# Rescheduling the attention-output evacuation and the key-transpose evacuation inside each group slot, on the Scalar and Vector engines

A Trainium2 kernel in raw Bass, reviewed for correctness before it was run.

## The reference

~~~python
import numpy as np
import jax
import jax.numpy as jnp
def _softmax(x, axis=-1):
    return jax.nn.softmax(x, axis=axis)
def _gelu(x):
    return jax.nn.gelu(x, approximate=True)
def _silu(x):
    return jax.nn.silu(x)
def _sigmoid(x):
    return jax.nn.sigmoid(x)
def _layernorm(x, axis=-1, eps=1e-05):
    m = jnp.mean(x, axis=axis, keepdims=True)
    v = jnp.var(x, axis=axis, keepdims=True)
    return (x - m) / jnp.sqrt(v + eps)
def _scatter_add(tgt, idx, src, axis=0):
    return tgt.at[idx].add(src)
def _segment_sum(src, seg, n):
    return jax.ops.segment_sum(src, seg, n)
kernel_name = 'mk_xattn_ffn_d1_seqx_r8_e18c1c'
def setup_inputs(seed: int=0):
    np.random.seed(seed)
    _w = jnp.asarray
    def _rec_inputs():
        import jax
        import jax.numpy as jnp
        _rk = jax.random.key(seed)
        x = -0.0005207 + 1.001 * jax.random.normal(jax.random.fold_in(_rk, 1), (8, 128, 256), jnp.float32)
        _lenS = 128 - jax.random.randint(jax.random.fold_in(_rk, 7), (8,), 0, max(1, 128 // 4) + 1, jnp.int32)
        _lenS2 = 128 - jax.random.randint(jax.random.fold_in(_rk, 8), (8,), 0, max(1, 128 // 4) + 1, jnp.int32)
        _ctx_2048P = jax.random.normal(jax.random.fold_in(_rk, 11), (8, 16, 256), jnp.float32)
        _ctx_2048c = jax.random.dirichlet(jax.random.fold_in(_rk, 511), 0.3 * jnp.ones((16,), jnp.float32), (8, 128))
        _ctx_2048t = jnp.einsum('bsk,bkd->bsd', _ctx_2048c, _ctx_2048P)
        _ctx_2048t = _ctx_2048t * jax.lax.rsqrt(jnp.mean(jnp.square(_ctx_2048t)) + 1e-12) * 0.953939
        ctx_2048 = 2.81802e-05 + 1.00001 * (_ctx_2048t + 0.3 * jax.random.normal(jax.random.fold_in(_rk, 611), (8, 128, 256), jnp.float32))
        pos_BxS2 = jnp.broadcast_to(jnp.arange(128, dtype=jnp.int32), (8, 128))
        itok_BxS_4096_4607 = jax.random.randint(jax.random.fold_in(_rk, 13), (8, 128), 512, 576, jnp.int32)
        return (x, ctx_2048, pos_BxS2, itok_BxS_4096_4607)
    x, ctx_2048, pos_BxS2, itok_BxS_4096_4607 = _rec_inputs()
    def _L0_xattn_setup():
        import jax, jax.numpy as jnp
        import numpy as np
        B, CTX, DRAFT, D = (2, 512, 64, 256)
        H, KVH, HD = (16, 4, 128)
        N_REP = H // KVH
        EPS = 1e-06
        THETA = 10000.0
        SCALE = 1.0 / np.sqrt(HD).astype(np.float32)
        def _rms_norm(x, w):
            v = jnp.mean(jnp.square(x.astype(jnp.float32)), axis=-1, keepdims=True)
            return (w * (x.astype(jnp.float32) * jax.lax.rsqrt(v + EPS))).astype(x.dtype)
        def _rotate_half(x):
            x1, x2 = jnp.split(x, 2, axis=-1)
            return jnp.concatenate((-x2, x1), axis=-1)
        def _rope(x, pos):
            inv_freq = 1.0 / THETA ** (jnp.arange(0, HD, 2, dtype=jnp.float32) / HD)
            freqs = pos.astype(jnp.float32)[:, None, :, None] * inv_freq
            emb = jnp.concatenate((freqs, freqs), axis=-1)
            return x * jnp.cos(emb) + _rotate_half(x) * jnp.sin(emb)
        key = jax.random.key(seed)
        ks = jax.random.split(key, 6)
        return {'draft_hidden': jax.random.normal(ks[0], (B, DRAFT, D), jnp.float32), 'context_hidden': jax.random.normal(ks[1], (B, CTX, D), jnp.float32), 'Wq': jax.random.normal(ks[2], (H * HD, D), jnp.float32) * 0.02, 'Wk': jax.random.normal(ks[3], (KVH * HD, D), jnp.float32) * 0.02, 'Wv': jax.random.normal(ks[4], (KVH * HD, D), jnp.float32) * 0.02, 'Wo': jax.random.normal(ks[5], (D, H * HD), jnp.float32) * 0.02, 'q_norm_w': jnp.ones((HD,), jnp.float32), 'k_norm_w': jnp.ones((HD,), jnp.float32), 'context_position_ids': jnp.broadcast_to(jnp.arange(CTX, dtype=jnp.int32), (B, CTX)), 'draft_position_ids': jnp.broadcast_to(CTX + jnp.arange(DRAFT, dtype=jnp.int32), (B, DRAFT))}
    _L0_xattn_all = _L0_xattn_setup()
    _L0_xattn_in = {k: v for k, v in _L0_xattn_all.items() if k in ('Wq', 'Wk', 'Wv', 'Wo', 'q_norm_w', 'k_norm_w')}
    del _L0_xattn_all
    def _L0_ffn_setup():
        import jax, jax.numpy as jnp
        import numpy as np
        H = 256
        E = 8
        K = 2
        I = 16
        key = jax.random.key(seed)
        k1, k2, k3, k4 = jax.random.split(key, 4)
        B, T = (2, 512)
        x = jax.random.normal(k1, (B, T, H), dtype=jnp.float32)
        router_w = jax.random.normal(k2, (E, H), dtype=jnp.float32) / np.sqrt(H)
        down_w = jax.random.normal(k3, (E, I, H), dtype=jnp.float32) / np.sqrt(H)
        up_w = jax.random.normal(k4, (E, H, I), dtype=jnp.float32) / np.sqrt(I)
        return {'x': x, 'router_w': router_w, 'down_w': down_w, 'up_w': up_w}
    _L0_ffn_all = _L0_ffn_setup()
    _L0_ffn_in = {k: v for k, v in _L0_ffn_all.items() if k in ('router_w', 'down_w', 'up_w')}
    del _L0_ffn_all
    return {'x': x, 'ctx_2048': ctx_2048, 'pos_BxS2': pos_BxS2, 'itok_BxS_4096_4607': itok_BxS_4096_4607, 'L0_xattn_Wq': _L0_xattn_in['Wq'], 'L0_xattn_Wk': _L0_xattn_in['Wk'], 'L0_xattn_Wv': _L0_xattn_in['Wv'], 'L0_xattn_Wo': _L0_xattn_in['Wo'], 'L0_xattn_q_norm_w': _L0_xattn_in['q_norm_w'], 'L0_xattn_k_norm_w': _L0_xattn_in['k_norm_w'], 'L0_ffn_router_w': _L0_ffn_in['router_w'], 'L0_ffn_down_w': _L0_ffn_in['down_w'], 'L0_ffn_up_w': _L0_ffn_in['up_w']}
def reference(x, ctx_2048, pos_BxS2, itok_BxS_4096_4607, L0_xattn_Wq, L0_xattn_Wk, L0_xattn_Wv, L0_xattn_Wo, L0_xattn_q_norm_w, L0_xattn_k_norm_w, L0_ffn_router_w, L0_ffn_down_w, L0_ffn_up_w):
    import jax
    import jax.numpy as jnp
    def _L0_xattn_ref(draft_hidden, context_hidden, Wq, Wk, Wv, Wo, q_norm_w, k_norm_w, context_position_ids, draft_position_ids):
        import jax, jax.numpy as jnp
        import numpy as np
        B, CTX, DRAFT, D = (2, 512, 64, 256)
        H, KVH, HD = (16, 4, 128)
        N_REP = H // KVH
        EPS = 1e-06
        THETA = 10000.0
        SCALE = 1.0 / np.sqrt(HD).astype(np.float32)
        def _rms_norm(x, w):
            v = jnp.mean(jnp.square(x.astype(jnp.float32)), axis=-1, keepdims=True)
            return (w * (x.astype(jnp.float32) * jax.lax.rsqrt(v + EPS))).astype(x.dtype)
        def _rotate_half(x):
            x1, x2 = jnp.split(x, 2, axis=-1)
            return jnp.concatenate((-x2, x1), axis=-1)
        def _rope(x, pos):
            inv_freq = 1.0 / THETA ** (jnp.arange(0, HD, 2, dtype=jnp.float32) / HD)
            freqs = pos.astype(jnp.float32)[:, None, :, None] * inv_freq
            emb = jnp.concatenate((freqs, freqs), axis=-1)
            return x * jnp.cos(emb) + _rotate_half(x) * jnp.sin(emb)
        bsz, draft_len, _ = draft_hidden.shape
        ctx_len = context_hidden.shape[1]
        total_len = ctx_len + draft_len
        q = (draft_hidden @ Wq.T).reshape(bsz, draft_len, H, HD)
        q = _rms_norm(q, q_norm_w).transpose(0, 2, 1, 3)
        kv_in = jnp.concatenate([context_hidden, draft_hidden], axis=1)
        k = (kv_in @ Wk.T).reshape(bsz, total_len, KVH, HD)
        v = (kv_in @ Wv.T).reshape(bsz, total_len, KVH, HD).transpose(0, 2, 1, 3)
        k = _rms_norm(k, k_norm_w).transpose(0, 2, 1, 3)
        full_position_ids = jnp.concatenate([context_position_ids, draft_position_ids], axis=1)
        q = _rope(q, draft_position_ids)
        k = _rope(k, full_position_ids)
        k = jnp.repeat(k, N_REP, axis=1)
        v = jnp.repeat(v, N_REP, axis=1)
        scores = jnp.einsum('bhqd,bhkd->bhqk', q, k) * SCALE
        probs = jax.nn.softmax(scores, axis=-1)
        attn = jnp.einsum('bhqk,bhkd->bhqd', probs, v)
        attn = attn.transpose(0, 2, 1, 3).reshape(bsz, draft_len, H * HD)
        return attn @ Wo.T
    def _L0_ffn_ref(x, router_w, down_w, up_w):
        import jax, jax.numpy as jnp
        import numpy as np
        H = 256
        E = 8
        K = 2
        I = 16
        logits = jnp.einsum('bth,eh->bte', x, router_w)
        weights = jax.nn.softmax(logits, axis=-1)
        top_w, top_idx = jax.lax.top_k(weights, K)
        topk_mask = jnp.sum(jax.nn.one_hot(top_idx, E, dtype=x.dtype), axis=-2)
        gate = weights * topk_mask
        h = jnp.einsum('bth,eih->beti', x, down_w)
        a = jax.nn.silu(h)
        expert_out = jnp.einsum('beti,ehi->beth', a, up_w)
        out = jnp.einsum('beth,bte->bth', expert_out, gate)
        return out
    x = x + _L0_xattn_ref(_layernorm(x, axis=-1), ctx_2048, L0_xattn_Wq, L0_xattn_Wk, L0_xattn_Wv, L0_xattn_Wo, L0_xattn_q_norm_w, L0_xattn_k_norm_w, pos_BxS2, itok_BxS_4096_4607)
    x = x + _L0_ffn_ref(_layernorm(x, axis=-1), L0_ffn_router_w, L0_ffn_down_w, L0_ffn_up_w)
    return x
_drawn_inputs = setup_inputs
def setup_inputs(seed=0):
    import zlib
    import numpy as np
    out = dict(_drawn_inputs(seed))
    spreads = {'L0_xattn_q_norm_w': (1.0, 0.6), 'L0_xattn_k_norm_w': (1.0, 0.6)}
    factors = {}
    for name, (base, spread) in spreads.items():
        noise = np.random.default_rng([zlib.crc32(name.encode()), seed]).standard_normal(out[name].shape)
        drawn = base * np.exp(spread * noise) if base else spread * noise
        out[name] = jnp.asarray(drawn.astype(out[name].dtype))
    for name, factor in factors.items():
        out[name] = (out[name] * factor).astype(out[name].dtype)
    return out
~~~

## The kernel before

This version passed the check below.

Parts that the change does not touch are left out, as marked.

~~~python
import math
from contextlib import ExitStack
import concourse.bass as bass
from concourse import mybir
F32 = mybir.dt.float32
F32R = mybir.dt.float32r
I32 = mybir.dt.int32
ALU = mybir.AluOpType
ACT = mybir.ActivationFunctionType
AX = mybir.AxisListType
B, S, D = 8, 128, 256
HEADS, KV, HD = 16, 4, 128
REP = HEADS // KV
P = 128
DT = D // P
HALF = HD // 2
NE, NI = 8, 16
EI = NE * NI
GRP = REP * HD
KEYS = 2 * S
CH = DT * GRP
GROUPS = B * KV
RMS_EPS, LN_EPS = 1e-6, 1e-5
PAIR = 2 * KV
LOOP_FROM = PAIR + 1
LOOP_TO = GROUPS - PAIR + 1
TAIL_TO = GROUPS + KV + 1
MAGIC = 1.5 * 2.0 ** 23
TWO_PI = (6.28125, 0.0019350051879882812, 3.019916050561733e-07)
# ... lines 30 to 33 left out
def xattn_ffn(nc, x_d, ctxT_d, pos_d, w_d, norm_d, ffn_in_d, up_d, freq_d, out_d):
# ... lines 35 to 37 left out
    with ExitStack() as ctx:
        def sb(name, shape, dt=F32):
            return ctx.enter_context(nc.sbuf_tensor(name, shape, dt))
        def sem(name):
            return ctx.enter_context(nc.semaphore(name))
# ... lines 43 to 51 left out
        RAW = 5
# ... lines 53 to 106 left out
        pT_lo = sb("pT_lo", [P, 2, REP * P], F32R)
        aT_hi = sb("aT_hi", [P, REP, P], F32R)
        aT_lo = sb("aT_lo", [P, REP, P], F32R)
        x2T = sb("x2T", [P, DT, P])
        lmax = sb("lmax", [P, 1])
# ... lines 112 to 123 left out
        def bank(name):
            return ctx.enter_context(nc.psum_tensor(name, [P, 512], F32))
# ... lines 126 to 129 left out
        ps_pT = [bank("ps_pT0"), bank("ps_pT1")]
        ps_att = ps_pT[1]
        ps_o = bank("ps_o")
        s_pos, s_small, s_xln, s_ctx, s_xres, s_store = (
# ... lines 134 to 144 left out
        s_ve = sem("ln_var_eps")
        s_bn2, s_mv2, s_rstd2, s_xn2 = sem("ln2_stats"), sem("ln2_mean_var"), sem("ln2_rstd"), sem("ln2_done")
        s_ve2 = sem("ln2_var_eps")
        s_xTps, s_xThi, s_xTlo = sem("xT_in_psum"), sem("xT_hi_made"), sem("xT_lo_made")
# ... lines 149 to 163 left out
        s_pTlo = [sem("pT_lo0"), sem("pT_lo1")]
        s_att, s_ahi, s_alo = sem("att_in_psum"), sem("att_hi_made"), sem("att_lo_made")
        s_wo = sem("projected")
        s_x2 = sem("residual_added")
# ... lines 168 to 296 left out
                    tables(g, tile, k_tab[p][:, tile], 1, s_ktab, KV // 4)
            def rsqrt(var, src, dst, done_add, done, eps, cols, n_add, step):
                g_.tensor_tensor(var, src, eps[:, 0:cols], ALU.add).then_inc(done_add, step)
                pool.wait_ge(done_add, n_add)
                g_.tensor_tensor(dst, var, neg_half[:, 0:cols], ALU.pow).then_inc(done, step)
            def ln1(g):
                pool.wait_ge(s_mv, g + KV)
                rsqrt(ve[:, 0:1], mv[:, 0, 1:2], rstd[:, 0:1], s_ve, s_rstd, ln_eps, 1, g + KV, KV)
            def q_add(g):
                pool.wait_ge(s_qprod, g + 1)
                rotate(g_, qrot, qcos, qsin).then_inc(s_qrot, 1)
            def q_scale(g):
                pool.wait_ge(s_qsq, g + 1)
                rsqrt(qve[:, :], qss[:, :], qscale[:, :], s_qve, s_qscale, rms_eps, REP, g + 1, 1)
            def k_rms(u):
                pool.wait_ge(s_ksq, u)
                rsqrt(kve[:, :], kss[:, :], krs[:, :], s_kve, s_krs, rms_eps, KV, u, half)
            def k_norm(u):
                pool.wait_ge(s_kadd, u)
                pool.wait_ge(s_krs, u)
                g_.tensor_tensor(krot_n[:, :, :], krot[:, :, :],
                                 krs[:, :].unsqueeze(2).to_broadcast([P, KV, HD]), ALU.mult).then_inc(s_kn, half)
            def k_rotate(u):
                pool.wait_ge(s_kprod, u)
                rotate(g_, krot, kcos, ksin).then_inc(s_kadd, half)
            def scale_probs(g):
                pool.wait_ge(s_rec[1], g + 1)
                g_.tensor_tensor(probs[:, 2:4, :], probs[:, 2:4, :],
                                 rsums[:, 2:4].unsqueeze(2).to_broadcast([P, 2, KEYS]), ALU.mult).then_inc(s_pn_pool, 1)
            pool.wait_ge(s_posf, 1)
            pool.wait_ge(s_pos, 32)
            for ins in angles(g_, later_trig):
                link(ins)
            g_.tensor_scalar(turns(later_trig), turns(later_trig), 1.0, -MAGIC,
                             ALU.mult, ALU.add).then_inc(s_turns, 1)
            ln1(0)
            pool.wait_ge(s_norm, 16)
            link(g_.tensor_scalar(norm_w[:, 1, :, :], norm_w[:, 1, :, :], math.sqrt(HD), 1.0, ALU.mult, ALU.mult))
            link(g_.tensor_scalar(norm_sw[:, :, 0, :], norm_w[:, :, 0, :], 1.0, 1.0, ALU.mult, ALU.mult))
            link(g_.tensor_scalar(norm_sw[:, :, 1, :], norm_w[:, :, 1, :], -1.0, 1.0, ALU.mult, ALU.mult))
            pool.wait_ge(s_trig, 2)
            k_tables(0, 0)
            q_tables(0, 0)
            w_lo_pool(wQ, 2)
            k_rms(2)
            k_norm(2)
            k_rms(4)
            pool.wait_ge(s_kTps, 2)
            k_norm(4)
            q_scale(0)
            ln1(KV)
            w_lo_pool(wQ + 1, 4)
            pool.wait_ge(s_kvps, 3)
            ctx_lo(32, 2 * KV)
            k_tables(KV, 1)
            def slot(g, n):
                s, b, p = flags(n)
                if n + 1 < GROUPS:
                    q_add(g + 1)
                if n < GROUPS:
                    scale_probs(g)
                if s == 1 and 1 <= b <= B:
                    pool.wait_ge(s_mv2, g - s)
                    rsqrt(ve[:, 1:2], mv[:, 1, 1:2], rstd[:, 1:2], s_ve2, s_rstd2, ln_eps, 1, g - s, KV)
                if n + 1 < GROUPS:
                    q_scale(g + 1)
                if s < 2 and b + 1 < B:
                    k_rotate(g - s + KV + 2 * (s + 1))
                    k_rms(g - s + KV + 2 * (s + 1))
                if s == 0 and b + 1 < B:
                    k_norm(g + KV + 2)
                if s == 2 and b + 1 < B:
                    pool.wait_ge(s_kTps, g - s + KV + 2)
                    k_norm(g - s + KV + 4)
                if s == 2 and b + 2 < B:
                    ln1(g - s + 2 * KV)
                if s == 2 and b + 1 < B:
                    q_tables(g - s + KV, 1 - p)
                if n == 2:
                    pool.wait_ge(s_trig, 4)
                if s == 2 and b + 2 < B:
                    k_tables(g - s + 2 * KV, p)
                if s == 3 and b + 2 < B:
                    pool.wait_ge(s_kvps, g - s + KV + 3)
                    ctx_lo((g - s + 3 * KV) * 4, g - s + 3 * KV)
                if n in w_pool:
                    w_lo_pool(*w_pool[n])
            run_slots(pool, slot)
        @block.scalar
        def _(act):
            a_ = nc.scalar
            def copy(dst, src):
                return a_.activation(dst, src, ACT.Copy)
            def split_w(c):
                act.wait_ge(s_w[c], 16)
                copy(w_hi[:, c, :], raw(c)).then_inc(s_whi, 1)
            def ctx_hi(b16):
                act.wait_ge(s_ctx, b16)
                copy(cT_hi[:, :, :], ctx_raw[:, :, :]).then_inc(s_chi, KV)
            def x_hi(g, p):
                act.wait_ge(s_xTps, g + KV)
                copy(xT_hi[p][:, :, :].rearrange("p t n -> p (t n)"), ps_tr[:, 0:D]).then_inc(s_xThi, KV)
            def squares(ps, ss, done, inc):
                for h in range(REP):
                    head = ps[:, h * HD:(h + 1) * HD]
                    ins = a_.activation(head, head, ACT.Square,
                                        accum_out=ss[:, h:h + 1])
                ins.then_inc(done, inc)
            def q_squares(g):
                act.wait_ge(s_qprod, g + 1)
                squares(ps_q, qss, s_qsq, 1)
            def k_squares(u, ps=ps_kv):
                act.wait_ge(s_kprod, u)
                squares(ps, kss, s_ksq, 2)
            def v_high(g, p, tile, ps=ps_kv):
                act.wait_ge(s_kvps, g + 3 + tile)
                copy(v_hi[p][:, tile, :], ps[:, :]).then_inc(s_vhi, 2)
            def k_high(u, p, tile, ps=ps_tr):
                act.wait_ge(s_kTps, u)
                copy(kT_hi[p][:, :, tile * S:(tile + 1) * S],
                     ps[:, :].rearrange("p (h n) -> p h n", h=KV)).then_inc(s_kThi, 2)
            def q_high(g, ps=ps_tr):
                act.wait_ge(s_qTps, g + 1)
                copy(qT_hi[:, :, :].rearrange("p h n -> p (h n)"), ps[:, :]).then_inc(s_qThi, 1)
            def gated(g):
                act.wait_ge(s_agTps, g - KV)
                copy(agT[:, :], ps_tr[:, 0:P]).then_inc(s_agT, KV)
            def sines(cols, n):
                act.wait_ge(s_ang, n)
                a_.activation(sin_t[:, cols], ang[:, cols], ACT.Sin).then_inc(s_trig, 1)
            def cosines(cols, n):
                a_.activation(turns(cols), ang[:, cols], ACT.Abs).then_inc(s_abs, 1)
                act.wait_ge(s_abs, n)
                a_.activation(cos_t[:, cols], turns(cols), ACT.Sin, bias=half_pi[:, 0:1],
                              scale=-1.0).then_inc(s_trig, 1)
            def p_high(g, j):
                act.wait_ge(s_pTps[j], g + 1)
                copy(pT_hi[:, :, pair_cols(j)],
                     ps_pT[j][:, :].rearrange("p (t n) -> p t n", t=2)).then_inc(s_pThi[j], 1)
            act.wait_ge(s_const, 4)
            a_.activation(warm[:, 0:1], half_pi[:, :], ACT.Sin)
            ctx_hi(16)
            split_w(wK)
            sines(first_trig, 1)
            cosines(first_trig, 1)
            x_hi(0, 0)
            split_w(wQ)
            split_w(wV)
            split_w(wQ + 1)
            k_squares(2)
            split_w(wQ + 2)
            act.wait_ge(s_kve, 2)
            k_squares(4, ps_s[0])
            split_w(wO)
            act.wait_ge(s_kvps, 3)
            ctx_hi(32)
            q_squares(0)
            k_high(2, 0, 0)
            v_high(0, 0, 0)
            v_high(0, 0, 1, ps_pT[0])
            q_high(0, ps_pT[1])
            k_high(4, 0, 1, ps_o)
            sines(later_trig, 2)
            cosines(later_trig, 2)
            a_.activation(warm[:, 1:2], half_pi[:, :], ACT.Exp)
            def slot(g, n):
                s, b, p = flags(n)
                if s == 3 and 1 <= b <= B:
                    act.wait_ge(s_lmax, g - s)
                    a_.activation(lexp[:, :], ps_kv[:, 0:NE], ACT.Exp, bias=lmax[:, 0:1], accum_out=lsum[:, 0:1])
                    a_.activation(htanh[:, :, :].rearrange("p e i -> p (e i)"), ps_kv[:, NE:NE + EI], ACT.Tanh,
                                  scale=0.5).then_inc(s_lact, KV)
                if s == 2 and 1 <= b <= B:
                    act.wait_ge(s_x2Tps, g - s)
                    copy(x2T[:, :, :].rearrange("p t n -> p (t n)"), ps_tr[:, 0:D]).then_inc(s_x2T, KV)
                for h in range(REP):
                    if n < GROUPS:
                        if h % 2 == 0:
                            act.wait_ge(s_bias[h // 2], g + 1)
                        ins = a_.activation(probs[:, h, :], ps_s[h // 2][:, (h % 2) * KEYS:(h % 2 + 1) * KEYS],
                                            ACT.Exp, bias=sbias[:, h:h + 1], scale=qscale[:, h:h + 1],
                                            accum_out=psums[:, h:h + 1])
                        if h % 2:
                            ins.then_inc(s_exp[h // 2], 1)
                if s in (2, 3) and b + 1 < B:
                    k_high(g - s + KV + 2 * (s - 1), 1 - p, s - 2)
                if n == GROUPS:
                    gated(g)
                if 1 <= n <= GROUPS:
                    act.wait_ge(s_att, g)
                    copy(aT_hi[:, :, :].rearrange("p h n -> p (h n)"), ps_att[:, :]).then_inc(s_ahi, 1)
                if s == 0 and 2 <= b <= B + 1 and n != GROUPS:
                    gated(g)
                if s == 2 and b + 1 < B:
                    v_high(g - s + KV, 1 - p, 0)
                if n + 1 < GROUPS:
                    q_squares(g + 1)
                    q_high(g + 1)
                if n < GROUPS:
                    p_high(g, 0)
                if s < 2 and b + 1 < B:
                    k_squares(g - s + KV + 2 * (s + 1))
                if s == 3 and b + 1 < B:
                    v_high(g - s + KV, 1 - p, 1)
                if n < GROUPS:
                    p_high(g, 1)
                if s == 0 and b + 1 < B:
                    x_hi(g + KV, 1 - p)
                if n < len(w_late):
                    for c in w_late[n]:
                        split_w(c)
                if s == 3 and b + 2 < B:
                    act.wait_ge(s_kvps, g - s + KV + 3)
                    ctx_hi((g - s + 3 * KV) * 4)
            run_slots(act, slot)
        @block.vector
        def _(dve):
            v_ = nc.vector
            count = [0]
            def link(ins):
                count[0] += 1
                ins.then_inc(s_dve, 1)
                dve.wait_ge(s_dve, count[0])
            def low(dst, src, hi):
                return v_.tensor_tensor(dst, src, hi.bitcast(F32), ALU.subtract)
            def split_w(c, n):
                dve.wait_ge(s_whi, n)
                low(w_lo[:, c, :], raw(c), w_hi[:, c, :]).then_inc(s_wlo_dve, 1)
            def ln1(g):
                dve.wait_ge(s_xln, (g + KV) * 4)
                v_.bn_stats(bn6[:, 0, :], x_ln[:, :]).then_inc(s_bn, KV)
            def ln1_moments(g):
                v_.bn_aggr(mv[:, 0, :], bn6[:, 0, :]).then_inc(s_mv, KV)
            def ln1_apply(g):
                dve.wait_ge(s_rstd, g + KV)
                v_.tensor_scalar(xn[:, :], x_ln[:, :], mv[:, 0, 0:1], rstd[:, 0:1],
                                 ALU.subtract, ALU.mult).then_inc(s_xn, KV)
            def x_low(g, p):
                dve.wait_ge(s_xThi, g + KV)
                low(xT_lo[p][:, :, :].rearrange("p t n -> p (t n)"), ps_tr[:, 0:D],
                    xT_hi[p][:, :, :].rearrange("p t n -> p (t n)")).then_inc(s_xTlo, KV)
            def products(ps, tab, c, s_):
                src = ps[:, :].rearrange("p (h d) -> p h d", h=REP)
                for kind, dst in ((0, c), (1, s_)):
                    t = tab[:, kind, :, :].rearrange("p a f -> p (a f)").unsqueeze(1).to_broadcast([P, REP, HD])
                    ins = v_.tensor_tensor(dst[:, :, :], src, t, ALU.mult)
                return ins
            def q_products(g, p):
                dve.wait_ge(s_qps, g + 1)
                products(ps_q, q_tab[p], qcos, qsin).then_inc(s_qprod, 1)
            def k_products(g, p, tile, ps=ps_kv):
                dve.wait_ge(s_kvps, g + 1 + tile)
                products(ps, k_tab[p][:, tile], kcos, ksin).then_inc(s_kprod, 2)
            def v_low(g, p, tile, ps=ps_kv):
                dve.wait_ge(s_vhi, g + 2 * (tile + 1))
                low(v_lo[p][:, tile, :], ps[:, :], v_hi[p][:, tile, :]).then_inc(s_vlo, 2)
            def k_low(u, p, tile, ps=ps_tr):
                dve.wait_ge(s_kThi, u)
                low(kT_lo[p][:, :, tile * S:(tile + 1) * S], ps[:, :].rearrange("p (h n) -> p h n", h=KV),
                    kT_hi[p][:, :, tile * S:(tile + 1) * S]).then_inc(s_kTlo, 2)
            def q_low(g, ps=ps_tr):
                dve.wait_ge(s_qThi, g + 1)
                low(qT_lo[:, :, :].rearrange("p h n -> p (h n)"), ps[:, :],
                    qT_hi[:, :, :].rearrange("p h n -> p (h n)")).then_inc(s_qTlo, 1)
            def subtract_turns(cols, part):
                link(v_.scalar_tensor_tensor(ang[:, cols], turns(cols), -part, ang[:, cols], ALU.mult, ALU.add))
            def clamp(cols):
                v_.tensor_scalar(ang[:, cols], ang[:, cols], PI_F32, -PI_F32, ALU.min, ALU.max).then_inc(s_ang, 1)
            dve.wait_ge(s_pos, 32)
            v_.tensor_copy(pos_f[:, :], pos_i[:, :]).then_inc(s_posf, 1)
            dve.wait_ge(s_posf, 1)
            for ins in angles(v_, first_trig):
                link(ins)
            link(v_.tensor_scalar(turns(first_trig), turns(first_trig), MAGIC, None, ALU.subtract))
            for part in TWO_PI:
                subtract_turns(first_trig, part)
            clamp(first_trig)
            ln1(0)
            dve.wait_ge(s_bn, KV)
            ln1_moments(0)
            dve.wait_ge(s_chi, KV)
            low(cT_lo[:, :, :], ctx_raw[:, :, :], cT_hi[:, :, :]).then_inc(s_clo, KV)
            ln1_apply(0)
            split_w(wK, 1)
            x_low(0, 0)
            dve.wait_ge(s_turns, 1)
            subtract_turns(later_trig, TWO_PI[0])
            dve.wait_ge(s_ktab, KV)
            k_products(0, 0, 0)
            dve.wait_ge(s_kprod, 2)
            rotate(v_, krot, kcos, ksin).then_inc(s_kadd, 2)
            dve.wait_ge(s_kadd, 2)
            k_products(0, 0, 1, ps_s[0])
            ln1(KV)
            split_w(wV, 3)
            dve.wait_ge(s_bn, 2 * KV)
            ln1_moments(KV)
            dve.wait_ge(s_qtab, KV)
            q_products(0, 0)
            dve.wait_ge(s_kprod, 4)
            dve.wait_ge(s_kn, 2)
            rotate(v_, krot, kcos, ksin).then_inc(s_kadd, 2)
            dve.wait_ge(s_qprod, 1)
            rotate(v_, qrot, qcos, qsin).then_inc(s_qrot, 1)
            subtract_turns(later_trig, TWO_PI[1])
            subtract_turns(later_trig, TWO_PI[2])
            clamp(later_trig)
            k_low(2, 0, 0)
            k_low(4, 0, 1, ps_o)
            q_low(0, ps_pT[1])
            v_low(0, 0, 0)
            v_low(0, 0, 1, ps_pT[0])
            def slot(g, n):
                s, b, p = flags(n)
                if s == 3 and 1 <= b <= B:
                    dve.wait_ge(s_h, g - s)
                    v_.tensor_reduce(lmax[:, 0:1], ps_kv[:, 0:NE], AX.X, ALU.max, negate=True).then_inc(s_lmax, KV)
                if n < GROUPS:
                    for t in range(2):
                        dve.wait_ge(s_score[t], g + 1)
                        v_.tensor_reduce(smax[:, 2 * t:2 * t + 2],
                                         ps_s[t][:, :].rearrange("p (h n) -> p h n", h=2),
                                         AX.X, ALU.max, negate=True).then_inc(s_max[t], 1)
                if n < GROUPS:
                    dve.wait_ge(s_qscale, g + 1)
                    for t in range(2):
                        dve.wait_ge(s_max[t], g + 1)
                        pair = slice(2 * t, 2 * t + 2)
                        v_.tensor_tensor(sbias[:, pair], smax[:, pair], qscale[:, pair],
                                         ALU.mult).then_inc(s_bias[t], 1)
                if s == 1 and b + 1 < B:
                    x_low(g - s + KV, 1 - p)
                gating = s == 3 and 1 <= b <= B
                if gating:
                    silu(g - s)
                    gate_step(g - s, 0)
                if s == 2 and b + 2 < B:
                    ln1(g - s + 2 * KV)
                if n + 1 < GROUPS:
                    if s == 3:
                        dve.wait_ge(s_qtab, g - s + 2 * KV)
                    if s == 2 and b + 2 < B:
                        dve.wait_ge(s_bn, g - s + 3 * KV)
                    q_products(g + 1, p if s < 3 else 1 - p)
                if s == 2 and b + 2 < B:
                    ln1_moments(g - s + 2 * KV)
                if gating:
                    gate_step(g - s, 1)
                if n < GROUPS:
                    reciprocals(g, 0)
                if s == 1 and 1 <= b <= B:
                    dve.wait_ge(s_xres, (g - s) * 4)
                    dve.wait_ge(s_wo, g - s)
                    if b > 1:
                        dve.wait_ge(s_out, g - s - KV)
                    v_.tensor_tensor(x2[:, :], ps_o[:, 0:D], x_res[:, :], ALU.add).then_inc(s_x2, KV)
                if n < GROUPS:
                    dve.wait_ge(s_rec[0], g + 1)
                    for h in range(2):
                        ins = v_.tensor_scalar(probs[:, h, :], probs[:, h, :], rsums[:, h:h + 1], None, ALU.mult)
                    ins.then_inc(s_pn_dve, 1)
                if s == 1 and 1 <= b <= B:
                    dve.wait_ge(s_x2, g - s)
                    v_.bn_stats(bn6[:, 1, :], x2[:, :]).then_inc(s_bn2, KV)
                if gating:
                    gate_step(g - s, 2)
                if n < GROUPS:
                    reciprocals(g, 1)
                if gating:
                    gate_step(g - s, 3)
                if s == 0 and b + 1 < B:
                    ln1_apply(g + KV)
                if s in (2, 3) and b + 1 < B:
                    k_low(g - s + KV + 2 * (s - 1), 1 - p, s - 2)
                if n == GROUPS:
                    add_experts(g, b)
                if 1 <= n <= GROUPS:
                    if s == 1 and b > 0:
                        dve.wait_ge(s_bn2, g - s)
                    dve.wait_ge(s_ahi, g)
                    low(aT_lo[:, :, :].rearrange("p h n -> p (h n)"), ps_att[:, :],
                        aT_hi[:, :, :].rearrange("p h n -> p (h n)")).then_inc(s_alo, 1)
                if s == 1 and 1 <= b <= B:
                    if n > GROUPS:
                        dve.wait_ge(s_bn2, g - s)
                    v_.bn_aggr(mv[:, 1, :], bn6[:, 1, :]).then_inc(s_mv2, KV)
                if gating:
                    gate_step(g - s, 4)
                if s < 2 and b + 1 < B:
                    if s == 0:
                        dve.wait_ge(s_ktab, g + 2 * KV)
                    else:
                        dve.wait_ge(s_kadd, g - s + KV + 2)
                    k_products(g - s + KV, 1 - p, s)
                if n == 0:
                    split_w(wO, 6)
                if s == 2 and b + 1 < B:
                    v_low(g - s + KV, 1 - p, 0)
                if gating:
                    gate_step(g - s, 5)
                if n + 1 < GROUPS:
                    q_low(g + 1)
                if gating:
                    gate_step(g - s, 6)
                if s == 1 and 1 <= b <= B:
                    dve.wait_ge(s_rstd2, g - s)
                    v_.tensor_scalar(xn2[:, :], x2[:, :], mv[:, 1, 0:1], rstd[:, 1:2],
                                     ALU.subtract, ALU.mult).then_inc(s_xn2, KV)
                if n < GROUPS:
                    p_low(g, 0)
                if s == 3 and b + 1 < B:
                    v_low(g - s + KV, 1 - p, 1)
                if s == 0 and 2 <= b <= B + 1 and n != GROUPS:
                    add_experts(g, b)
                if n < 2:
                    split_w(*((wQ + 2, 5), (wQ + 3, 7))[n])
                if n < GROUPS:
                    p_low(g, 1)
            def add_experts(g, b):
                dve.wait_ge(s_y, g - KV)
                if b > 2:
                    dve.wait_ge(s_store, (g - 2 * KV) * 4)
                v_.tensor_tensor(x_out[:, :], ps_q[:, 0:D], x2[:, :], ALU.add).then_inc(s_out, KV)
            def p_low(g, j):
                dve.wait_ge(s_pThi[j], g + 1)
                low(pT_lo[:, :, pair_cols(j)], ps_pT[j][:, :].rearrange("p (t n) -> p t n", t=2),
                    pT_hi[:, :, pair_cols(j)]).then_inc(s_pTlo[j], 1)
            def reciprocals(g, pair):
                dve.wait_ge(s_exp[pair], g + 1)
                heads = slice(2 * pair, 2 * pair + 2)
                v_.reciprocal(rsums[:, heads], psums[:, heads]).then_inc(s_rec[pair], 1)
            def silu(g):
                dve.wait_ge(s_lact, g)
                v_.scalar_tensor_tensor(silu2[:, :, :].rearrange("p e i -> p (e i)"),
                                        htanh[:, :, :].rearrange("p e i -> p (e i)"), 1.0,
                                        ps_kv[:, NE:NE + EI], ALU.add, ALU.mult).then_inc(s_silu, KV)
            def gate_step(g, step):
                mine = lexp[:, :].unsqueeze(2).to_broadcast([P, NE, NE])
                other = lexp[:, :].unsqueeze(1).to_broadcast([P, NE, NE])
                if step > 0:
                    dve.wait_ge(s_f, (g - KV) * 2 + (2 * KV if step == 6 else step))
                if step == 0:
                    v_.tensor_tensor(beats[:, :, :], other, mine, ALU.is_gt)
                    v_.tensor_tensor(ties[:, :, :], other, mine, ALU.is_equal).then_inc(s_f, 1)
                if step == 1:
                    v_.tensor_tensor(ties[:, :, :], ties[:, :, :], earlier[:, :, :], ALU.mult)
                    v_.reciprocal(lrec[:, :], lsum[:, :]).then_inc(s_f, 1)
                if step == 2:
                    v_.tensor_tensor(beats[:, :, :], beats[:, :, :], ties[:, :, :], ALU.add).then_inc(s_f, 1)
                if step == 3:
                    v_.tensor_reduce(rank[:, :], beats[:, :, :], AX.X, ALU.add).then_inc(s_f, 1)
                if step == 4:
                    v_.scalar_tensor_tensor(gate[:, :], rank[:, :], 1.5, lexp[:, :],
                                            ALU.is_lt, ALU.mult).then_inc(s_f, 1)
                if step == 5:
                    v_.tensor_scalar(gate_n[:, :], gate[:, :], lrec[:, 0:1], 0.5,
                                     ALU.mult, ALU.mult).then_inc(s_f, 2 * KV - 5)
                if step == 6:
                    v_.tensor_tensor(act_g[:, :, :], silu2[:, :, :],
                                     gate_n[:, :].unsqueeze(2).to_broadcast([P, NE, NI]), ALU.mult).then_inc(s_gate, KV)
            run_slots(dve, slot)
        @block.tensor
        def _(pe):
            t_ = nc.tensor
            def three(out, l_hi, l_lo, r_hi, r_lo, first, last):
                t_.matmul(out, l_hi, r_lo, start=first, stop=False)
                t_.matmul(out, l_lo, r_hi, start=False, stop=False)
                return t_.matmul(out, l_hi, r_hi, start=False, stop=last)
            def flip(out, src):
                return t_.matmul(out, src, ident[:, :], is_transpose=True, start=True, stop=True)
            def keep_busy(flips, ps):
                with pe.Fori(0, flips // 4):
                    for _ in range(4):
                        flip(ps[:, 0:P], ident[:, :])
            def project(ps, l_hi, l_lo, c):
                for t in range(DT):
                    cols = slice(t * GRP, (t + 1) * GRP)
                    ins = three(ps[:, :], l_hi[:, t, :], l_lo[:, t, :], w_hi[:, c, cols], w_lo[:, c, cols],
                                t == 0, t == DT - 1)
                return ins
            def x_flip(g):
                pe.wait_ge(s_xn, g + KV)
                for t in range(DT):
                    ins = flip(ps_tr[:, t * P:(t + 1) * P], xn[:, t * P:(t + 1) * P])
                ins.then_inc(s_xTps, KV)
            def queries(g, p, s):
                after(pe, s_qsq, g)
                project(ps_q, xT_hi[p], xT_lo[p], wQ + s).then_inc(s_qps, 1)
            def kv_unit(g, p, u, ps=ps_kv):
                if u == 0:
                    pe.wait_ge(s_chi, g + KV)
                    pe.wait_ge(s_clo, g + KV)
                if u == 1:
                    pe.wait_ge(s_xTlo, g + KV)
                l_hi, l_lo = (cT_hi, cT_lo) if u % 2 == 0 else (xT_hi[p], xT_lo[p])
                project(ps, l_hi, l_lo, wK if u < 2 else wV).then_inc(s_kvps, 1)
            def k_flip(u, ps=ps_tr):
                pe.wait_ge(s_kn, u)
                for h in range(KV):
                    ins = flip(ps[:, h * P:(h + 1) * P], krot_n[:, h, :])
                ins.then_inc(s_kTps, 2)
            def q_flip(g, ps=ps_tr):
                pe.wait_ge(s_qrot, g + 1)
                for h in range(REP):
                    ins = flip(ps[:, h * P:(h + 1) * P], qrot[:, h, :])
                ins.then_inc(s_qTps, 1)
            def scores(g, p, s):
                pe.wait_ge(s_qTlo, g + 1)
                for h in range(REP):
                    if h % 2 == 0:
                        after(pe, s_exp[h // 2], g)
                    ins = three(ps_s[h // 2][:, (h % 2) * KEYS:(h % 2 + 1) * KEYS], qT_hi[:, h, :], qT_lo[:, h, :],
                                kT_hi[p][:, s, :], kT_lo[p][:, s, :], True, True)
                    if h % 2:
                        ins.then_inc(s_score[h // 2], 1)
            def p_flip(g, j):
                pe.wait_ge((s_pn_dve, s_pn_pool)[j], g + 1)
                for t in range(2):
                    for h in range(2):
                        at = (2 * t + h) * P
                        ins = flip(ps_pT[j][:, at:at + P], probs[:, 2 * j + h, t * P:(t + 1) * P])
                ins.then_inc(s_pTps[j], 1)
            def values(g, p, s):
                cols = slice(s * HD, (s + 1) * HD)
                pe.wait_ge(s_pTlo[1], g + 1)
                pe.wait_ge(s_pTlo[0], g + 1)
                for t in range(2):
                    ins = three(ps_att[:, :], v_hi[p][:, t, cols], v_lo[p][:, t, cols], pT_hi[:, t, :],
                                pT_lo[:, t, :], t == 0, t == 1)
                ins.then_inc(s_att, 1)
            def gated_flip(g):
                pe.wait_ge(s_gate, g - KV)
                flip(ps_tr[:, 0:P], act_g[:, :, :].rearrange("p e i -> p (e i)")).then_inc(s_agTps, KV)
            def experts_out(g):
                pe.wait_ge(s_agT, g - KV)
                t_.matmul(ps_q[:, 0:D], agT[:, :], up_w[:, :], start=True, stop=True).then_inc(s_y, KV)
            def output(g, s):
                pe.wait_ge(s_alo, g + 1)
                for h in range(REP):
                    cols = slice(h * D, (h + 1) * D)
                    ins = three(ps_o[:, 0:D], aT_hi[:, h, :], aT_lo[:, h, :], w_hi[:, wO + s, cols],
                                w_lo[:, wO + s, cols], s == 0 and h == 0, s == KV - 1 and h == REP - 1)
                ins.then_inc(s_wo, 1)
            pe.wait_ge(s_const, 4)
            keep_busy(28, ps_tr)
            x_flip(0)
            pe.wait_ge(s_wlo_dve, 1)
            kv_unit(0, 0, 0)
            kv_unit(0, 0, 1, ps_s[0])
            pe.wait_ge(s_wlo_pool, 1)
            queries(0, 0, 0)
            pe.wait_ge(s_wlo_dve, 2)
            pe.wait_ge(s_ksq, 2)
            kv_unit(0, 0, 2)
# ... lines 851 to 856 left out
            def slot(g, n):
# ... lines 858 to 909 left out
                if n == GROUPS - 1:
                    pe.wait_ge(s_alo, g)
                    p_flip(g, 1)
                if n + 1 < GROUPS:
# ... lines 914 to 954 left out
def kernel(**inputs):
# ... lines 956 to 980 left out
    args = [nc.dram_tensor(f"in_{name}", a.shape, mybir.dt.from_np(a.dtype), kind="ExternalInput").ap()
            for name, a in data.items()]
    args.append(nc.dram_tensor("out", (B, S, D), F32, kind="ExternalOutput").ap())
# ... lines 984 to 987 left out
~~~

## The change

The change shortens the per-group critical path by evacuating PSUM earlier. In the first two slots of a batch, the Scalar engine copies the previous group's attention output between the third and fourth exponentials, and the Vector engine makes its low part before the second pair of reciprocals. The Tensor engine can then project that output and reuse the shared bank sooner. In the last two slots, the high copy of the transposed keys takes the same place between the exponentials.

~~~diff
--- before.py
+++ after.py
@@ -428,8 +428,11 @@
                 a_.activation(turns(cols), ang[:, cols], ACT.Abs).then_inc(s_abs, 1)
                 act.wait_ge(s_abs, n)
                 a_.activation(cos_t[:, cols], turns(cols), ACT.Sin, bias=half_pi[:, 0:1],
                               scale=-1.0).then_inc(s_trig, 1)
+            def att_high(g):
+                act.wait_ge(s_att, g)
+                copy(aT_hi[:, :, :].rearrange("p h n -> p (h n)"), ps_att[:, :]).then_inc(s_ahi, 1)
             def p_high(g, j):
                 act.wait_ge(s_pTps[j], g + 1)
                 copy(pT_hi[:, :, pair_cols(j)],
                      ps_pT[j][:, :].rearrange("p (t n) -> p t n", t=2)).then_inc(s_pThi[j], 1)
@@ -477,15 +480,18 @@
                                             ACT.Exp, bias=sbias[:, h:h + 1], scale=qscale[:, h:h + 1],
                                             accum_out=psums[:, h:h + 1])
                         if h % 2:
                             ins.then_inc(s_exp[h // 2], 1)
-                if s in (2, 3) and b + 1 < B:
+                    if h == 2 and s in (0,1) and 1 <= n < GROUPS:
+                        att_high(g)
+                    if h == 2 and s in (2,3) and b + 1 < B:
+                        k_high(g - s + KV + 2 * (s - 1), 1 - p, s - 2)
+                if s in (2, 3) and not (s in (2,3)) and b + 1 < B:
                     k_high(g - s + KV + 2 * (s - 1), 1 - p, s - 2)
                 if n == GROUPS:
                     gated(g)
-                if 1 <= n <= GROUPS:
-                    act.wait_ge(s_att, g)
-                    copy(aT_hi[:, :, :].rearrange("p h n -> p (h n)"), ps_att[:, :]).then_inc(s_ahi, 1)
+                if 1 <= n <= GROUPS and not (s in (0,1) and n < GROUPS):
+                    att_high(g)
                 if s == 0 and 2 <= b <= B + 1 and n != GROUPS:
                     gated(g)
                 if s == 2 and b + 1 < B:
                     v_high(g - s + KV, 1 - p, 0)
@@ -659,9 +665,13 @@
                     dve.wait_ge(s_x2, g - s)
                     v_.bn_stats(bn6[:, 1, :], x2[:, :]).then_inc(s_bn2, KV)
                 if gating:
                     gate_step(g - s, 2)
-                if n < GROUPS:
+                if 1 <= n < GROUPS and s in (0,1):
+                    att_low(g)
+                if n < GROUPS:
+                    if s == 1 and b > 0:
+                        dve.wait_ge(s_bn2, g - s)
                     reciprocals(g, 1)
                 if gating:
                     gate_step(g - s, 3)
                 if s == 0 and b + 1 < B:
@@ -669,14 +679,10 @@
                 if s in (2, 3) and b + 1 < B:
                     k_low(g - s + KV + 2 * (s - 1), 1 - p, s - 2)
                 if n == GROUPS:
                     add_experts(g, b)
-                if 1 <= n <= GROUPS:
-                    if s == 1 and b > 0:
-                        dve.wait_ge(s_bn2, g - s)
-                    dve.wait_ge(s_ahi, g)
-                    low(aT_lo[:, :, :].rearrange("p h n -> p (h n)"), ps_att[:, :],
-                        aT_hi[:, :, :].rearrange("p h n -> p (h n)")).then_inc(s_alo, 1)
+                if 1 <= n <= GROUPS and not (s in (0,1) and n < GROUPS):
+                    att_low(g)
                 if s == 1 and 1 <= b <= B:
                     if n > GROUPS:
                         dve.wait_ge(s_bn2, g - s)
                     v_.bn_aggr(mv[:, 1, :], bn6[:, 1, :]).then_inc(s_mv2, KV)
@@ -711,8 +717,12 @@
                 if n < 2:
                     split_w(*((wQ + 2, 5), (wQ + 3, 7))[n])
                 if n < GROUPS:
                     p_low(g, 1)
+            def att_low(g):
+                dve.wait_ge(s_ahi, g)
+                low(aT_lo[:, :, :].rearrange("p h n -> p (h n)"), ps_att[:, :],
+                    aT_hi[:, :, :].rearrange("p h n -> p (h n)")).then_inc(s_alo, 1)
             def add_experts(g, b):
                 dve.wait_ge(s_y, g - KV)
                 if b > 2:
                     dve.wait_ge(s_store, (g - 2 * KV) * 4)
~~~

## The check

The check is the build for the chip, then a run in the instruction-level simulator with its race detector on. The run must end, and the outputs must be finite and agree with the reference within bounds. The ways it can end:

A. it passes
B. a data race: two accesses to the same memory (SBUF, PSUM or DRAM) that nothing orders, a PSUM bank conflict among them
C. a semaphore race: a wait that different increments can meet, or an increment or clear that is not ordered with a wait and can change what the wait sees
D. deadlock or hang: instructions wait on each other for ever, whether the build finds the cycle, the simulator stops, or the run times out
E. NaN or inf turns up in an output or on the way
F. wrong values: finite, but they differ from the reference by more than the check allows
G. a read of memory that was never written or still holds another tile's data, or an access out of bounds
H. the build refuses the kernel: no space, an operand or instruction that the hardware rules do not allow, or a check of the builder such as low-precision accumulation
I. the chip stops the program with an error

## The review, before the run

The semaphores are hand-written and every engine runs in order. The change therefore adds some program-order edges and removes others. The risks are a new cycle, or a pair of accesses that only a removed edge ordered.

**Counts.** `att_high` runs early when `s in (0,1) and 1 <= n < GROUPS`, and late when `1 <= n <= GROUPS and not (s in (0,1) and n < GROUPS)`. The two conditions split n = 1..32 exactly, so `s_ahi` still ends at 32. `att_low` uses the same split, so `s_alo` also ends at 32. `k_high` runs once per slot with s = 2 or 3 and `b + 1 < B`. The remaining old branch, `s in (2, 3) and not (s in (2,3))`, is dead. The looped slots 9..16 stand for 17..24 as well, and every new condition has the same value in both trips.

**Deadlock through `att_high`.** The fourth exponential of g now waits for `s_att >= g`, which is `values(g-1)`.
- A cycle needs `values(g-1)` to depend on that exponential.
- `s_exp[1]` feeds `scores(g+1)` and `reciprocals(g, 1)`. `scores(g+1)` needs `q_high(g+1)`, which already followed `att_high(g)`.
- The reciprocals feed `scale_probs(g)` and then `p_flip(g, 1)`. That flip writes `ps_pT[1]`, which is `ps_att`, so it must follow `s_alo >= g`.
- Further Pool work is also blocked. `q_scale(g+1)` needs `q_squares(g+1)`, and at s = 1 the second layernorm needs `s_mv2`. Both were already after the attention copies.

**Deadlock through `att_low`.** It now precedes `reciprocals(g, 1)` and, at s = 0, `ln1_apply`.
- The dangerous case is `x_flip(g+KV)` standing before `values(g-1)` on the Tensor engine.
- `x_flip` overwrites `ps_tr[:, 0:D]`. The Scalar engine reads that bank in the order `q_high(g+1)`, then `x_hi`.
- `x_flip` must therefore follow `q_low(g+1)`, hence `q_high(g+1)`, hence `att_high(g)` and `values(g-1)`. No cycle.

**Deadlock through `k_high`.** At s = 2 it needs `k_flip(4b+6)`, whose `s_kn` comes from the Pool's s = 0 slot. At s = 3 it needs `k_flip(4b+8)`, whose `k_norm` runs in the Pool's s = 2 slot, one slot earlier. A `p_flip(g, 1)` ahead of `k_flip` would already have deadlocked the old order, where `k_high` preceded `att_high`.

**Races from removed edges.** The third exponential still waits on `s_bias[1]`; the fourth has no wait of its own. The moved copies therefore keep every cross-engine wait that used to precede them.
- `aT_hi` and `aT_lo` keep their `s_att` and `s_ahi` guards against the previous projection.
- `ps_s[1]` is protected by `after(pe, s_exp[h // 2], g)`.
- `sbias`, `psums` and `rsums` stay behind `s_exp`, `s_bias` and `s_rec`; `qscale` is rewritten only after `s_rec[1]` and `s_qsq`.
- `xn` is read after `s_xn`.
- `kT_hi[1-p]` was last read by the previous batch's scores, all before `scores(g)`.

**PSUM banks.** The Trainium skill's page "PSUM — Partial Sum Buffer" says two engines on one bank and quadrant at once raise a collision. For `ps_att` the chain is `s_att`, `s_ahi`, `s_alo`, then the next flip. For `ps_tr` it is `s_kTps`, `s_kThi`, `s_kTlo`. Neither chain changed.

**`bn6`.** The `s_bn2` wait moved before `reciprocals(g, 1)` for s = 1, b > 0, n < GROUPS. It still precedes `bn_aggr`, and its value matches: at n = 5, `g - s` = 4 after one increment of KV. Slot 33 keeps its own wait under `n > GROUPS`.

**Shapes, tables, numerics.** Operands and arithmetic are unchanged. Copy is a filler function in the sets, so placing it between exponentials needs no other table. `att_low` is defined before `run_slots(dve, slot)` uses it.

**Least trust.** The Tensor engine's slot body is not shown. The placement of `values`, `k_flip` and `x_flip` is inferred from the version that passed.

A 0.86, B 0.04, C 0.01, D 0.06, E 0.005, F 0.01, G 0.005, H 0.005, I 0.005

Forecast: A

## The result

The version passed the check.

## An earlier try

An earlier version of this change failed with a data race:

~~~text
RaceCondition: Single-core race (core 0)
WRITE(bn6) without proper synchronization with prior op WRITE(bn6) which is DVE instruction #137, but this WRITE is only synchronized with DVE instructions through #134.
Prior Instruction I-1691 : DVE BNStats out=[dt.float32@bn6_set+6:[[12, 128], [1, 6]]] in=[dt.float32@later_tokens_set:[[768, 128], [1, 256]]]  update:S[ln2_stats]+=4
Current Instruction I-1693 : DVE BNStats out=[dt.float32@bn6_set+6:[[12, 128], [1, 6]]] in=[dt.float32@later_tokens_set:[[768, 128], [1, 256]]]  update:S[ln2_stats]+=4
~~~

From that version to this one:

~~~diff
--- before.py
+++ after.py
@@ -660,21 +660,18 @@
                     dve.wait_ge(s_rec[0], g + 1)
                     for h in range(2):
                         ins = v_.tensor_scalar(probs[:, h, :], probs[:, h, :], rsums[:, h:h + 1], None, ALU.mult)
                     ins.then_inc(s_pn_dve, 1)
                 if s == 1 and 1 <= b <= B:
                     dve.wait_ge(s_x2, g - s)
                     v_.bn_stats(bn6[:, 1, :], x2[:, :]).then_inc(s_bn2, KV)
                 if gating:
                     gate_step(g - s, 2)
-                if s == 1 and 1 <= b <= B:
-                    dve.wait_ge(s_x2, g - s)
-                    v_.bn_stats(bn6[:, 1, :], x2[:, :]).then_inc(s_bn2, KV)
                 if 1 <= n < GROUPS and s in (0,1):
                     att_low(g)
                 if n < GROUPS:
                     if s == 1 and b > 0:
                         dve.wait_ge(s_bn2, g - s)
                     reciprocals(g, 1)
                 if gating:
                     gate_step(g - s, 3)
                 if s == 0 and b + 1 < B:
~~~

## Which parts matter

Each of these was run through the same check:

- the change without its part at lines 485 to 487 (from `if 1 <= n <= GROUPS:`) of the kernel before: failed with a data race ("RaceCondition: Single-core race (core 0) / WRITE(aT_hi) without proper synchronization with prior op WRITE(aT_hi) which is Activation instruction #56, but this WRITE is only synchronized with Activation instructions through #49. / Prior Instruction I-802 : ACT Activation wait:S[att_in_psum]>=1 out=[dt.float32r@aT_hi_set:[[512, 128], [1, 512]]] in=[dt.float32@ps_pT1_set:[[512, 128], [1, 512]], 0, 1, 0] func=ActivationFunctionType.Copy  update:S[att_hi_made]++1")
- the change without its part at lines 673 to 678 (from `if 1 <= n <= GROUPS:`) of the kernel before: failed with a data race ("RaceCondition: Single-core race (core 0) / WRITE(aT_lo) without proper synchronization with prior op WRITE(aT_lo) which is DVE instruction #67, but this WRITE is only synchronized with DVE instructions through #64. / Prior Instruction I-1553 : DVE TensorTensor wait:S[att_hi_made]>=1 out=[dt.float32r@aT_lo_set:[[512, 128], [1, 512]]] in=[dt.float32@ps_pT1_set:[[512, 128], [1, 512]], dt.float32@aT_hi_set:[[512, 128], [1, 512]]] op=AluOpType.subtract  update:S[att_lo_made]++1")

## Why

The change moves work inside one slot. It holds because each moved piece still runs exactly once in each slot in which it ran before and keeps the waits it needs. The runs test the first property directly for the two attention copies.

**`aT_hi`.** The early call fires on `if h == 2 and s in (0,1) and 1 <= n < GROUPS:`. The late call fires on `if 1 <= n <= GROUPS and not (s in (0,1) and n < GROUPS):`. For n = 1..32 exactly one is true.
- With the old `if 1 <= n <= GROUPS:` block left in, slots 1 to 31 with s = 0 or 1 copy twice in code order. The detector stopped at `WRITE(aT_hi)`, ordered only through Activation instruction #49 when the prior write was #56. The prior write waited for `att_in_psum` >= 1, so this is g = 1.
- Both copies wait for the same value, `s_att >= g`. Nothing stands between them that proves the first has finished.
- The extra increment would also have put `s_ahi` ahead of its count, so a later `dve.wait_ge(s_ahi, g)` could pass too soon. The race was reported first.

**`aT_lo`.** The Vector side has the same split. With its old block left in, the run failed at `WRITE(aT_lo)`, #67 against #64.

**The end of the range.** Slot 32 has s = 0, so only `n < GROUPS` inside the negation keeps its late copy. Without that term neither branch would fire there, `s_ahi` would stop at 31, and `pe.wait_ge(s_alo, g + 1)` in `output(31, 3)` would wait for 32 for ever (not run).

**`bn6`.** The earlier try issued the `bn_stats` block twice in one slot. The report shows two writes to `bn6_set`, each with `update:S[ln2_stats]+=4`. The fix deletes the second block. The moved wait, `dve.wait_ge(s_bn2, g - s)`, covers the same slots as before: s = 1, b > 0 gives n = 5, 9, ..., 29. It still precedes `bn_aggr`. Slot 33 uses the wait under `if n > GROUPS:`.

**Edges removed.** On the Scalar engine the moved copies pass only the fourth exponential, which has no wait of its own; waits stand at `if h % 2 == 0:`. On the Vector engine, in slots 1 to 31 with s = 0 or 1, `att_low` no longer follows the wait on `s_exp[1]`, nor, at s = 0 with `b + 1 < B`, the one on `s_rstd`, nor, at s = 1 with `b > 0`, the one on its own engine's `s_bn2`. It needs none of them: it touches `aT_lo`, `aT_hi` and `ps_att`. The Tensor-engine progress behind `s_exp[1]` is still covered, because the Vector engine has already waited for `s_score[1] >= g + 1` in the same slot.

**Edges added.** In slots 1 to 31 with s = 0 or 1, the Scalar engine in code order stops at `act.wait_ge(s_att, g)` before the fourth exponential of g. `values(g-1)` on the Tensor engine must release it. A cycle would need `values(g-1)` to stand behind something that wants that exponential, such as `scores(g+1)` through `after(pe, s_exp[h // 2], g)`. The run ended, so no such order exists. The same holds for `att_low` ahead of `reciprocals(g, 1)`. The flip that depends on those reciprocals overwrites `ps_pT[1]`, which is `ps_att`, so it has to follow `s_alo` in any case.

**Keys.** `k_high` still runs once, with the same `s_kTps` count. Dropping the contradiction in `s in (2, 3) and not (s in (2,3))` would restore a second copy and probably a race on `kT_hi` (not run).

**Not settled.** The Tensor engine's slot order is inferred from the pass. No run isolates the `k_high` move, and none shows that the change saves time.

## On a chip

The Trainium skill's page "PSUM — Partial Sum Buffer" says the chip does not arbitrate two engines on one bank and quadrant but raises an error, so the attention output in `ps_att` relies on the chain `s_att`, `s_ahi`, `s_alo`, next flip, and the transposed probabilities in the same bank, `ps_pT[1]`, on `s_pTps[1]`, `s_pThi[1]`, `s_pTlo[1]`; the race detector accepted both. Nothing shown gives a chip run or a time, so the speed gain is open.

## The review in hindsight

The forecast was right. The deciding step was the count: "The two conditions split n = 1..32 exactly". Both left-out-part runs fail as soon as that split is broken. The check of `bn6` ("Slot 33 keeps its own wait under `n > GROUPS`") also covered the buffer on which the earlier try raced.

One step was thin. "The moved copies therefore keep every cross-engine wait that used to precede them" is argued from the exponentials, so it covers the Scalar engine only. On the Vector engine `att_low` did lose two earlier cross-engine waits, `s_exp[1]` and, at s = 0 with `b + 1 < B`, `s_rstd`, and at s = 1 with `b > 0` the wait on its own engine's `s_bn2`. The review did not list them as lost to `att_low`. They prove harmless, because `dve.wait_ge(s_score[t], g + 1)` comes earlier in the slot and `att_low` uses none of the results they guard.

The deadlock argument relied on the Tensor order being consistent with the old version, and the review said so.

## What to carry to other kernels

When an instruction is moved by adding a conditional early copy, check that the old site carries the exact complement of the condition within its old range, including the last trip. In all three failing runs here a block was issued twice in one slot, and the detector reported the second write to the same buffer. Two instructions on one in-order engine that wait for the same semaphore value are not ordered against each other by that wait. For every move, also list the waits the instruction no longer follows, engine by engine, and show that what they guarded is not touched or is covered elsewhere.
